# Slot counts and SBUF budget of the working tiles in the two-stream, four-layer graph network

A Trainium2 kernel in Tile, reviewed for correctness before it was run.

## The reference

~~~python
import numpy as np
import jax
import jax.numpy as jnp
def _softmax(x, axis=-1):
    return jax.nn.softmax(x, axis=axis)
def _gelu(x):
    return jax.nn.gelu(x, approximate=True)
def _silu(x):
    return jax.nn.silu(x)
def _sigmoid(x):
    return jax.nn.sigmoid(x)
def _layernorm(x, axis=-1, eps=1e-5):
    m = jnp.mean(x, axis=axis, keepdims=True)
    v = jnp.var(x, axis=axis, keepdims=True)
    return (x - m) / jnp.sqrt(v + eps)
def _scatter_add(tgt, idx, src, axis=0):
    return tgt.at[idx].add(src)
def _segment_sum(src, seg, n):
    return jax.ops.segment_sum(src, seg, n)
kernel_name = 'mk_adj_preln_d4_adj_128_a4db48'
def setup_inputs(seed: int = 0):
    np.random.seed(seed)
    _w = jnp.asarray
    def _rec_inputs():
        import jax
        import jax.numpy as jnp
        _gk = jax.random.key(seed)
        x = -0.0005207 + 1.001 * jax.random.normal(jax.random.fold_in(_gk, 1), (8, 2048, 128), jnp.float32)
        _a = jax.random.bernoulli(jax.random.fold_in(_gk, 2), 0.015625, (2048, 2048))
        _a = jnp.logical_or(_a, jnp.swapaxes(_a, -1, -2))
        _a = jnp.logical_or(_a, jnp.eye(2048, dtype=bool))
        adj = _a.astype(jnp.int32)
        return x, adj
    x, adj = _rec_inputs()
    def _L0_gnn_setup():
        import jax, jax.numpy as jnp
        import numpy as np
        NEG_BIG = -9000000000000000.0
        key = jax.random.key(seed)
        k1, k2, k3, k4 = jax.random.split(key, 4)
        B, N, C, D = (8, 2048, 128, 128)
        x = jax.random.normal(k1, (B, N, C), dtype=jnp.float32)
        adj = jax.random.randint(k2, (N, N), 0, 2, dtype=jnp.int32)
        W = jax.random.normal(k3, (D, C), dtype=jnp.float32) * (1.0 / np.sqrt(C))
        a = jax.random.normal(k4, (1, 2 * D), dtype=jnp.float32) * (1.0 / np.sqrt(2 * D))
        return {'x': x, 'adj': adj, 'W': W, 'a': a}
    _L0_gnn_all = _L0_gnn_setup()
    _L0_gnn_in = {k: v for k, v in _L0_gnn_all.items() if k in ('W', 'a', )}
    del _L0_gnn_all
    def _L1_gnn_setup():
        import jax, jax.numpy as jnp
        import numpy as np
        NEG_BIG = -9000000000000000.0
        LEAKY_SLOPE = 0.2
        key = jax.random.key(seed)
        k1, k2, k3, k4 = jax.random.split(key, 4)
        B, N, F_in, F_out = (8, 2048, 128, 128)
        h = jax.random.normal(k1, (B, N, F_in), dtype=jnp.float32)
        adj = jax.random.randint(k2, (N, N), 0, 2).astype(jnp.int32)
        W = jax.random.normal(k3, (F_in, F_out), dtype=jnp.float32) * 0.05
        a = jax.random.normal(k4, (2 * F_out,), dtype=jnp.float32) * 0.05
        return {'h': h, 'adj': adj, 'W': W, 'a': a}
    _L1_gnn_all = _L1_gnn_setup()
    _L1_gnn_in = {k: v for k, v in _L1_gnn_all.items() if k in ('W', 'a', )}
    del _L1_gnn_all
    def _L2_gnn_setup():
        import jax, jax.numpy as jnp
        import numpy as np
        NUM_HEADS = 4
        ALPHA = 0.2
        key = jax.random.key(seed)
        k1, k2 = jax.random.split(key)
        input_tensor = jax.random.normal(k1, (2, 4096, 128), dtype=jnp.float32)
        adj_matrix = jax.random.randint(k2, (4096, 4096), 0, 2, dtype=jnp.int32)
        return {'input_tensor': input_tensor, 'adj_matrix': adj_matrix}
    _L2_gnn_all = _L2_gnn_setup()
    _L2_gnn_in = {k: v for k, v in _L2_gnn_all.items() if k in ()}
    del _L2_gnn_all
    def _L3_gnn_setup():
        import jax, jax.numpy as jnp
        import numpy as np
        ALPHA = 0.2
        LN_EPS = 1e-05
        NEG_INF = -9000000000000000.0
        key = jax.random.key(seed)
        ks = jax.random.split(key, 6)
        B, N, Fin, Fout = (8, 2048, 128, 128)
        x = jax.random.normal(ks[0], (B, N, Fin), dtype=jnp.float32)
        adj = jax.random.randint(ks[1], (N, N), 0, 2, dtype=jnp.int32)
        W = jax.random.normal(ks[2], (Fin, Fout), dtype=jnp.float32) * 0.05
        a = jax.random.normal(ks[3], (2 * Fout, 1), dtype=jnp.float32) * 0.05
        node_weights = jax.random.normal(ks[4], (N,), dtype=jnp.float32)
        node_bias = jnp.zeros((N,), dtype=jnp.float32)
        ln_gamma = jnp.ones((Fout,), dtype=jnp.float32)
        ln_beta = jnp.zeros((Fout,), dtype=jnp.float32)
        return {'x': x, 'adj': adj, 'W': W, 'a': a, 'node_weights': node_weights, 'node_bias': node_bias, 'ln_gamma': ln_gamma, 'ln_beta': ln_beta}
    _L3_gnn_all = _L3_gnn_setup()
    _L3_gnn_in = {k: v for k, v in _L3_gnn_all.items() if k in ('W', 'a', 'node_weights', 'node_bias', 'ln_gamma', 'ln_beta', )}
    del _L3_gnn_all
    return {
        "x": x,
        "adj": adj,
        "L0_gnn_W": _L0_gnn_in["W"],
        "L0_gnn_a": _L0_gnn_in["a"],
        "L1_gnn_W": _L1_gnn_in["W"],
        "L1_gnn_a": _L1_gnn_in["a"],
        "L3_gnn_W": _L3_gnn_in["W"],
        "L3_gnn_a": _L3_gnn_in["a"],
        "L3_gnn_node_weights": _L3_gnn_in["node_weights"],
        "L3_gnn_node_bias": _L3_gnn_in["node_bias"],
        "L3_gnn_ln_gamma": _L3_gnn_in["ln_gamma"],
        "L3_gnn_ln_beta": _L3_gnn_in["ln_beta"],
    }
def reference(x, adj, L0_gnn_W, L0_gnn_a, L1_gnn_W, L1_gnn_a, L3_gnn_W, L3_gnn_a, L3_gnn_node_weights, L3_gnn_node_bias, L3_gnn_ln_gamma, L3_gnn_ln_beta):
    import jax
    import jax.numpy as jnp
    def _L0_gnn_ref(x, adj, W, a):
        import jax, jax.numpy as jnp
        import numpy as np
        NEG_BIG = -9000000000000000.0
        Wh = jnp.einsum('bnc,dc->bnd', x, W)
        D = Wh.shape[-1]
        a1, a2 = (a[0, :D], a[0, D:])
        f1 = Wh @ a1
        f2 = Wh @ a2
        e = jax.nn.leaky_relu(f1[:, :, None] + f2[:, None, :], negative_slope=0.2)
        e = jnp.where(adj[None] > 0, e, NEG_BIG)
        attention = jax.nn.softmax(e, axis=-1)
        h_prime = jnp.einsum('bij,bjd->bid', attention, Wh)
        return jax.nn.elu(h_prime)
    def _L1_gnn_ref(h, adj, W, a):
        import jax, jax.numpy as jnp
        import numpy as np
        NEG_BIG = -9000000000000000.0
        LEAKY_SLOPE = 0.2
        Wh = jnp.einsum('bnf,fo->bno', h, W)
        F_out = Wh.shape[-1]
        a_src, a_dst = (a[:F_out], a[F_out:])
        s_src = jnp.einsum('bnf,f->bn', Wh, a_src)
        s_dst = jnp.einsum('bnf,f->bn', Wh, a_dst)
        e = jax.nn.leaky_relu(s_src[:, :, None] + s_dst[:, None, :], negative_slope=LEAKY_SLOPE)
        masked = jnp.where(adj[None, :, :] > 0, e, NEG_BIG)
        attention = jax.nn.softmax(masked, axis=-1)
        h_prime = jnp.einsum('bij,bjf->bif', attention, Wh)
        return h_prime
    def _L2_gnn_ref(input_tensor, adj_matrix):
        import jax, jax.numpy as jnp
        import numpy as np
        NUM_HEADS = 4
        ALPHA = 0.2
        B, S, F = input_tensor.shape
        H = NUM_HEADS
        x = input_tensor.reshape(B, S, H, F // H)
        scores = jnp.einsum('bihk,bjhk->bhij', x, x)
        scores = jax.nn.leaky_relu(scores, negative_slope=ALPHA)
        scores = jnp.where(adj_matrix[None, None, :, :] == 0, -jnp.inf, scores)
        probs = jax.nn.softmax(scores, axis=-1)
        out = jnp.einsum('bhij,bjhk->bihk', probs, x)
        return out.reshape(B, S, F)
    def _L3_gnn_ref(x, adj, W, a, node_weights, node_bias, ln_gamma, ln_beta):
        import jax, jax.numpy as jnp
        import numpy as np
        ALPHA = 0.2
        LN_EPS = 1e-05
        NEG_INF = -9000000000000000.0
        x = x * node_weights[None, :, None] + node_bias[None, :, None] + x
        Fout = W.shape[1]
        h = jnp.einsum('bnf,fo->bno', x, W)
        mu = jnp.mean(h, axis=-1, keepdims=True)
        var = jnp.mean((h - mu) ** 2, axis=-1, keepdims=True)
        h = (h - mu) * jax.lax.rsqrt(var + LN_EPS) * ln_gamma + ln_beta
        residual = h
        a1, a2 = (a[:Fout, 0], a[Fout:, 0])
        s1 = h @ a1
        s2 = h @ a2
        e = jax.nn.leaky_relu(s1[:, :, None] + s2[:, None, :], negative_slope=ALPHA)
        attention = jnp.where(adj[None, :, :] > 0, e, NEG_INF)
        attention = jax.nn.softmax(attention, axis=-1)
        h_prime = jnp.einsum('bij,bjo->bio', attention, h) + residual
        return jax.nn.elu(h_prime)
    h = jnp.maximum(_layernorm(x, axis=-1), 0.0)
    x = x + _L0_gnn_ref(h, adj, L0_gnn_W, L0_gnn_a)
    h = jnp.maximum(_layernorm(x, axis=-1), 0.0)
    x = x + _L1_gnn_ref(h, adj, L1_gnn_W, L1_gnn_a)
    h = jnp.maximum(_layernorm(x, axis=-1), 0.0)
    x = x + _L2_gnn_ref(h, adj)
    h = jnp.maximum(_layernorm(x, axis=-1), 0.0)
    x = x + _L3_gnn_ref(h, adj, L3_gnn_W, L3_gnn_a, L3_gnn_node_weights, L3_gnn_node_bias, L3_gnn_ln_gamma, L3_gnn_ln_beta)
    return x
~~~

## The kernel before

This version deadlocked:

~~~text
DeadlockException: Deadlock detected!
Tile x_4295 (needed by I-4296, InstDMACopy from kernel.py::119) is waiting for a slot of tag 'x' (without tag= or offset=, a tile's tag is its name) of pool 'big' (bufs=2); all of that tag's slots are held by x_1154, x_174.
If the tiles on a line above must be live at the same time, raise bufs= for their tag or give some of them another tag.
  line 549, in kernel: with tile.TileContext(nc) as tc:
~~~

~~~python
from contextlib import ExitStack
import concourse.bass as bass
import concourse.tile as tile
from concourse import mybir
from concourse._compat import with_exitstack
from concourse.masks import make_identity
F32 = mybir.dt.float32
F32R = mybir.dt.float32r
BF16 = mybir.dt.bfloat16
I32 = mybir.dt.int32
U8 = mybir.dt.uint8
AF = mybir.ActivationFunctionType
OP = mybir.AluOpType
PSUM = bass.MemoryType.PSUM
P = 128
HEADS = 4
HD = 32
HE = HD + 1
SLOPE = 0.2
EPS = 1e-5
L2_SHIFT = -64.0
FAR = 2.0**53
LIMIT = 60.0
@with_exitstack
def adj_preln_d4(ctx: ExitStack, tc: tile.TileContext, x, adj, w0, a0, w1, a1, w3, a3,
                 node_w, node_b, gamma, beta, out):
    nc = tc.nc
    B, N, C = x.shape
    NB = N // P
    HB = NB // 2
    NG = NB // 4
    CE = C + 1
    assert B % 2 == 0 and C == P and N == 2048 and HEADS * HD == C
    const = ctx.enter_context(tc.tile_pool(name="const", bufs=1))
    prep = ExitStack()
    pw = prep.enter_context(tc.tile_pool(name="pw", bufs=1, space=PSUM)).tile([P, 512], F32, name="pw")
    ident = const.tile([P, P], F32, name="ident")
    make_identity(nc, ident)
    ident_h = const.tile([P, P], BF16, name="ident_h")
    nc.vector.tensor_copy(ident_h, ident)
    shift = const.tile([P, 1], F32, name="shift")
    nc.vector.memset(shift, L2_SHIFT)
    neg_half = const.tile([P, NB], F32, name="neg_half")
    nc.vector.memset(neg_half, -0.5)
    ones = const.tile([P, P], F32, name="ones")
    nc.vector.memset(ones, 1.0)
    def load(src, shape, name):
        t = const.tile(shape, F32, name=name)
        nc.scalar.dma_start(out=t, in_=src)
        return t
    w0_sb = load(w0, [P, C], "w0_sb")
    w1_sb = load(w1, [P, C], "w1_sb")
    w3_sb = load(w3, [P, C], "w3_sb")
    a0_sb = load(a0.rearrange("o (t p) -> p (o t)", p=P), [P, 2], "a0_sb")
    a1_sb = load(a1.rearrange("(t p) -> p t", p=P), [P, 2], "a1_sb")
    a3_sb = load(a3.rearrange("(t p) o -> p (t o)", p=P), [P, 2], "a3_sb")
    nw_sb = load(node_w.rearrange("(n p) -> p n", p=P), [P, NB], "nw_sb")
    nb_sb = load(node_b.rearrange("(n p) -> p n", p=P), [P, NB], "nb_sb")
    gamma_col = load(gamma.rearrange("(p o) -> p o", o=1), [P, 1], "gamma_col")
    beta_col = load(beta.rearrange("(p o) -> p o", o=1), [P, 1], "beta_col")
    gamma_sb = load(gamma.partition_broadcast(P), [P, C], "gamma_sb")
    beta_sb = load(beta.partition_broadcast(P), [P, C], "beta_sb")
    def transposed(src, name):
        nc.tensor.transpose(pw[:, :P], src, ident)
        t = const.tile([P, P], F32, name=name)
        nc.vector.tensor_copy(t, pw[:, :P])
        return t
    def projected(w_io, w_oi, a_sb, name):
        rhs = const.tile([P, C + 2], F32, name=f"rhs{name}")
        nc.vector.tensor_copy(rhs[:, :C], w_io)
        nc.tensor.matmul(pw[:, :2], lhsT=w_oi, rhs=a_sb, start=True, stop=True)
        nc.vector.tensor_copy(rhs[:, C:], pw[:, :2])
        return rhs
    rhs0 = projected(transposed(w0_sb, "w0_t"), w0_sb, a0_sb, "0")
    rhs1 = projected(w1_sb, transposed(w1_sb, "w1_t"), a1_sb, "1")
    ga = const.tile([P, 4], F32, name="ga")
    nc.vector.tensor_mul(ga[:, 0:2], a3_sb, gamma_col.to_broadcast([P, 2]))
    nc.vector.tensor_mul(ga[:, 2:4], a3_sb, beta_col.to_broadcast([P, 2]))
    rhs3 = projected(w3_sb, transposed(w3_sb, "w3_t"), ga[:, 0:2], "3")
    nc.tensor.matmul(pw[:, :4], lhsT=ones, rhs=ga, start=True, stop=True)
    tot3 = const.tile([P, 4], F32, name="tot3")
    nc.vector.tensor_copy(tot3, pw[:, :4])
    nw1_sb = const.tile([P, NB], F32, name="nw1_sb")
    nc.vector.tensor_scalar(nw1_sb, nw_sb, 1.0, None, op0=OP.add)
    beta2_sb = const.tile([P, C], F32, name="beta2_sb")
    nc.vector.tensor_scalar(beta2_sb, beta_sb, 2.0, None, op0=OP.mult)
    sq = const.tile([P, 6], F32, name="sq")
    for k, t in enumerate((rhs0[:, C:], rhs1[:, C:], ga[:, 0:2])):
        nc.vector.tensor_mul(sq[:, k * 2:k * 2 + 2], t, t)
    nc.tensor.matmul(pw[:, :6], lhsT=ones, rhs=sq, start=True, stop=True)
    far = const.tile([P, 8], F32, name="far")
    nc.vector.tensor_scalar(far[:, :6], pw[:, :6], (LIMIT * 0.5) ** 2 / C, None, op0=OP.is_le)
    nc.vector.tensor_mul(far[:, 6:8], tot3[:, 2:4], tot3[:, 2:4])
    nc.vector.tensor_scalar(far[:, 6:8], far[:, 6:8], (LIMIT * 0.5) ** 2, None, op0=OP.is_le)
    near = const.tile([P, 2], F32, name="near")
    nc.vector.tensor_reduce(near[:, 0:1], far, axis=mybir.AxisListType.X, op=OP.min)
    near_i = const.tile([P, 1], I32, name="near_i")
    nc.vector.tensor_copy(near_i, near[:, 0:1])
    prep.close()
    def run(ctx, general):
        stat = ctx.enter_context(tc.tile_pool(name="stat", bufs=2))
        big = ctx.enter_context(tc.tile_pool(name="big", bufs=2))
        held = ctx.enter_context(tc.tile_pool(name="held", bufs=1))
        psum = ctx.enter_context(tc.tile_pool(name="psum", bufs=1, space=PSUM))
        ps = psum.tile([P, 8, 512], F32, name="ps")
        SCORES = (6, 4, 2)
        SUMS = ((5, 6, 7), (2, 1, 0))
        turn = [0]
        def score_banks():
            turn[0] = (turn[0] + 1) % 3
            return SCORES[turn[0]]
        def z_tile():
            return big.tile([P, N], F32, tag="z", name="z", bufs=3)
        def half_tile(name):
            return big.tile([P, HB, C], F32, tag=name, name=name)
        X = {}
        def load_x(b):
            X[b] = big.tile([P, NB, C], F32, tag="x", name="x")
            nc.sync.dma_start(out=X[b], in_=x[b].rearrange("(n p) c -> p n c", p=P))
        load_x(0)
        edge_t = held.tile([P, NB, N], U8, name="edge_t")
        for i in range(NB):
            raw = big.tile([P, N], I32, tag="z", name="raw", bufs=3)
            nc.sync.dma_start(out=raw, in_=adj[i * P:(i + 1) * P, :])
            edge = big.tile([P, N], BF16, tag="hw", name="edge")
            nc.vector.tensor_scalar(edge, raw, 0.0, None, op0=OP.is_gt)
            lo = (i % 3) * 2
            pv = ps[:, lo:lo + 2, :].rearrange("p b t -> p (b t)").bitcast(BF16)
            pv = pv.rearrange("p (k t) -> p k t", t=P)
            for k in range(NB):
                nc.tensor.transpose(pv[:, k, :], edge[:, k * P:(k + 1) * P], ident_h)
            nc.scalar.copy(edge_t[:, :, i * P:(i + 1) * P], pv)
        hi_lo = held.tile([P, 2, N], F32R, name="hi_lo")
        lo_hi = held.tile([P, 2, N], F32R, name="lo_hi")
        hv = held.tile([P, NB, HEADS, HE], F32, name="hv")
        nc.gpsimd.memset(hv[:, :, :, HD:HE], 1.0)
        def moments_part(st, mv, block, n0, n1):
            for n in range(n0, n1):
                nc.vector.bn_stats(out=st[:, n, :], in_=block(n))
                nc.vector.bn_aggr(out=mv[:, n, :], in_=st[:, n, :])
        def moments_end(mv, name):
            var = stat.tile([P, NB], F32, tag="var", name=f"var{name}")
            nc.vector.tensor_scalar(var, mv[:, :, 1], EPS, None, op0=OP.add)
            rstd = stat.tile([P, NB], F32, tag=f"rstd{name}", name=f"rstd{name}")
            nc.gpsimd.tensor_tensor(out=rstd, in0=var, in1=neg_half, op=OP.pow)
            nmr = stat.tile([P, NB], F32, tag=f"nmr{name}", name=f"nmr{name}")
            nc.vector.scalar_tensor_tensor(nmr, mv[:, :, 0], -1.0, rstd, op0=OP.mult, op1=OP.mult)
            return rstd, nmr
        class Unit:
            def __init__(self, b, layer):
                self.b, self.layer = b, layer
            def begin(self, banks):
                b, layer = self.b, self.layer
                out = []
                def first():
                    if b not in X:
                        load_x(b)
                    self.xb = X[b]
                    self.st = stat.tile([P, NB, 6], F32, tag="st", name="stx")
                    self.mv = stat.tile([P, NB, 2], F32, tag="mv", name="mvx")
                def stats(q):
                    moments_part(self.st, self.mv, lambda n: self.xb[:, n, :], q * 4, q * 4 + 4)
                def end():
                    self.rstd, self.nmr = moments_end(self.mv, "x")
                    self.hw = [None, None]
                    if layer == 2:
                        self.h_t = big.tile([P, N], F32R, tag="h_t", name="h_hi", bufs=1)
                        self.l_t = big.tile([P, N], F32R, tag="y", name="h_lo")
                    else:
                        self.h_t = big.tile([P, N], F32, tag="h_t", name="h_t", bufs=1)
                        self.y = big.tile([P, NB, CE], F32, tag="y", name="y")
                        self.cr = stat.tile([P, 2, NB], F32, tag="cr", name="cr")
                def rows(q):
                    half = q // 2
                    if q % 2 == 0:
                        self.hw[half] = half_tile("hw")
                    for k in range(4):
                        n = q * 4 + k
                        h = self.hw[half][:, q % 2 * 4 + k, :]
                        nc.scalar.activation(h, self.xb[:, n, :], AF.Relu,
                                             scale=self.rstd[:, n:n + 1], bias=self.nmr[:, n:n + 1])
                def scaled(q):
                    for k in range(4):
                        n = q * 4 + k
                        h = self.hw[q // 2][:, q % 2 * 4 + k, :]
                        nc.vector.tensor_scalar(h, h, nw1_sb[:, n:n + 1], nb_sb[:, n:n + 1],
                                                op0=OP.mult, op1=OP.add)
                def kept(half):
                    nc.vector.tensor_copy(
                        hv[:, half * HB:(half + 1) * HB, :, :HD],
                        self.hw[half].rearrange("p n (h d) -> p n h d", d=HD))
                def turned(half):
                    lo = banks()
                    pv = ps[:, lo:lo + 2, :]
                    pk = pv.rearrange("p b (k t) -> p (b k) t", t=P)
                    for k in range(HB):
                        nc.tensor.transpose(pk[:, k, :], self.hw[half][:, k, :], ident)
                    flat = pv.rearrange("p b t -> p (b t)")
                    sl = slice(half * N // 2, (half + 1) * N // 2)
                    nc.scalar.copy(self.h_t[:, sl], flat)
                    if layer == 2:
                        nc.vector.tensor_sub(self.l_t[:, sl], flat, self.h_t[:, sl].bitcast(F32))
                def stacked():
                    hi, lo = self.h_t.bitcast(F32), self.l_t.bitcast(F32)
                    for head in range(HEADS):
                        pair, at = head // 2, head % 2 * 64
                        rows_ = slice(head * HD, (head + 1) * HD)
                        for t, first_, second in ((hi_lo, hi, lo), (lo_hi, lo, hi)):
                            tf = t.bitcast(F32)
                            nc.sync.dma_start(out=tf[at:at + HD, pair, :], in_=first_[rows_, :])
                            nc.sync.dma_start(out=tf[at + HD:at + 64, pair, :],
                                              in_=second[rows_, :])
                def project(q):
                    lo = banks()
                    pv = ps[:, lo:lo + 2, :].rearrange("p b (k c) -> p (b k) c", c=256)
                    rhs = {0: rhs0, 1: rhs1, 3: rhs3}[layer]
                    for k in range(4):
                        n = q * 4 + k
                        nc.tensor.matmul(pv[:, k, :C + 2], lhsT=self.h_t[:, n * P:(n + 1) * P],
                                         rhs=rhs, start=True, stop=True)
                    sl = slice(q * 4, q * 4 + 4)
                    if layer == 3:
                        if q == 0:
                            self.wh = big.tile([P, NB, C], F32, tag="wh", name="wh", bufs=1)
                            self.sraw = stat.tile([P, 2, NB], F32, tag="sraw", name="sraw")
                        nc.scalar.copy(self.wh[:, sl, :], pv[:, :, :C])
                        nc.vector.tensor_copy(self.sraw[:, :, sl],
                                              pv[:, :, C:C + 2].rearrange("p k c -> p c k"))
                        return
                    self.exps(pv[:, :, C], pv[:, :, C + 1], sl)
                    nc.vector.tensor_mul(self.y[:, sl, :C], pv[:, :, :C],
                                         self.y[:, sl, C:CE].to_broadcast([P, 4, C]))
                def norm_first():
                    self.st = stat.tile([P, NB, 6], F32, tag="st", name="sth")
                    self.mv = stat.tile([P, NB, 2], F32, tag="mv", name="mvh")
                def norm_stats(q):
                    moments_part(self.st, self.mv, lambda n: self.wh[:, n, :], q * 4, q * 4 + 4)
                def norm_end():
                    self.rstd3, self.nmr3 = rstd, nmr = moments_end(self.mv, "h")
                    s = stat.tile([P, 2, NB], F32, tag="s3", name="s3")
                    for k in range(2):
                        nc.vector.tensor_scalar(s[:, k, :], nmr, tot3[:, k:k + 1],
                                                tot3[:, 2 + k:3 + k], op0=OP.mult, op1=OP.add)
                        nc.vector.tensor_mul(self.sraw[:, k, :], self.sraw[:, k, :], rstd)
                    nc.vector.tensor_add(s, s, self.sraw)
                    self.exps(s[:, 0, :], s[:, 1, :], slice(0, NB))
                def normed(q):
                    for n in range(q * 4, q * 4 + 4):
                        nc.scalar.activation(self.wh[:, n, :], self.wh[:, n, :], AF.Identity,
                                             scale=self.rstd3[:, n:n + 1], bias=self.nmr3[:, n:n + 1])
                def weighted(q):
                    sl = slice(q * 4, q * 4 + 4)
                    nc.vector.tensor_mul(self.y[:, sl, :C], self.wh[:, sl, :],
                                         self.y[:, sl, C:CE].to_broadcast([P, 4, C]))
                def spread(half):
                    if half == 0:
                        self.r = big.tile([P, N], F32, tag="r", name="r")
                    which = 0 if general else 1
                    lo = banks()
                    pv = ps[:, lo:lo + 2, :]
                    pk = pv.rearrange("p b (k t) -> p (b k) t", t=P)
                    for k in range(HB):
                        n = half * HB + k
                        nc.tensor.transpose(pk[:, k, :], self.cr[:, which, n:n + 1].to_broadcast([P, P]), ident)
                    nc.scalar.copy(self.r[:, half * N // 2:(half + 1) * N // 2],
                                   pv.rearrange("p b t -> p (b t)"))
                def add(f, *a):
                    out.append(lambda: f(*a))
                add(first)
                for q in range(4):
                    add(stats, q)
                add(end)
                add(lambda: None)
                for q in range(3):
                    add(rows, q)
                    if layer == 3:
                        add(scaled, q)
                if layer == 2:
                    add(kept, 0)
                add(turned, 0)
                add(rows, 3)
                if layer == 3:
                    add(scaled, 3)
                add(lambda: None)
                if layer == 2:
                    add(kept, 1)
                add(turned, 1)
                if layer == 2:
                    add(stacked)
                    return out
                for q in range(4):
                    add(project, q)
                if layer == 3:
                    add(norm_first)
                    for q in range(4):
                        add(norm_stats, q)
                    add(norm_end)
                    add(lambda: None)
                    for q in range(4):
                        add(normed, q)
                        if q:
                            add(weighted, q - 1)
                    add(weighted, 3)
                add(spread, 0)
                add(spread, 1)
                return out
            def exps(self, s1, s2, sl):
                if general:
                    nc.gpsimd.memset(self.y[:, sl, C], 1.0)
                    nc.scalar.mul(self.cr[:, 0, sl], s2, 1.0 / FAR)
                    nc.scalar.copy(self.cr[:, 1, sl], s1)
                    return
                nc.scalar.activation(self.y[:, sl, C], s2, AF.Exp, scale=SLOPE)
                nc.scalar.activation(self.cr[:, 0, sl], s2, AF.Exp, scale=1.0 - SLOPE)
                nc.scalar.activation(self.cr[:, 1, sl], s1, AF.Exp, scale=SLOPE - 1.0)
            def out_first(self, half, later):
                layer = self.layer
                xs = X[self.b][:, half * HB:(half + 1) * HB, :]
                r = stat.tile([P, HB], F32, tag="rs", name="rs")
                a = half_tile("oa") if layer != 1 else None
                e = half_tile("oe") if layer == 0 else None
                for g in range(3):
                    i0, i1 = g * 3, min(g * 3 + 3, HB)
                    acc = ps[:, SUMS[half][g], :(i1 - i0) * CE].rearrange("p (k c) -> p k c", c=CE)
                    nc.vector.reciprocal(r[:, i0:i1], acc[:, :, C])
                    for i in range(i0, i1):
                        o = acc[:, i - i0, :C]
                        if layer == 1:
                            nc.vector.scalar_tensor_tensor(xs[:, i, :], o, r[:, i:i + 1], xs[:, i, :],
                                                           op0=OP.mult, op1=OP.add)
                        elif layer == 0:
                            nc.scalar.activation(e[:, i, :], o, AF.Exp, scale=r[:, i:i + 1])
                            nc.scalar.activation(a[:, i, :], o, AF.Relu, scale=r[:, i:i + 1])
                        else:
                            nc.scalar.activation(a[:, i, :], o, AF.Copy, scale=r[:, i:i + 1])
                if layer == 0:
                    later(8.0, lambda: self.out_elu(xs, a, e))
                elif layer == 3:
                    later(6.0, lambda: self.out_norm(half, xs, a, later))
            def out_norm(self, half, xs, a, later):
                nc.vector.tensor_add(a, a, self.wh[:, half * HB:(half + 1) * HB, :])
                nc.vector.tensor_mul(a, a, gamma_sb[:, None, :].to_broadcast([P, HB, C]))
                nc.vector.tensor_add(a, a, beta2_sb[:, None, :].to_broadcast([P, HB, C]))
                e = half_tile("oe")
                nc.scalar.activation(e, a, AF.Exp)
                nc.scalar.activation(a, a, AF.Relu)
                def last():
                    self.out_elu(xs, a, e)
                    lo = half * HB * P
                    nc.sync.dma_start(
                        out=out[self.b, lo:lo + HB * P, :].rearrange("(n p) c -> p n c", p=P),
                        in_=xs)
                    if half == 1:
                        del X[self.b]
                later(6.0, last)
            def out_elu(self, xs, a, e):
                nc.vector.scalar_tensor_tensor(xs, e, 1.0, xs, op0=OP.min, op1=OP.add)
                nc.vector.scalar_tensor_tensor(xs, a, -1.0, xs, op0=OP.add, op1=OP.add)
        class Gat(Unit):
            steps = NB
            us = 4.0
            def front(self, s):
                half, jj = divmod(s, HB)
                z = z_tile().rearrange("p (j t) -> p j t", j=2)
                sl = slice(half * N // 2, (half + 1) * N // 2)
                for j in range(2):
                    jb = jj * 2 + j
                    nc.vector.scalar_tensor_tensor(z[:, j, :], self.r[:, sl],
                                                   self.cr[:, 0, jb:jb + 1], edge_t[:, jb, sl],
                                                   op0=OP.max, op1=OP.mult)
                self.z = getattr(self, "z", {})
                self.z[s] = z
            def back(self, s, later):
                half, jj = divmod(s, HB)
                z = self.z.pop(s)
                for j in range(2):
                    jb = jj * 2 + j
                    for i in range(HB):
                        k = i % 3
                        nc.tensor.matmul(ps[:, SUMS[half][i // 3], k * CE:(k + 1) * CE],
                                         lhsT=z[:, j, i * P:(i + 1) * P], rhs=self.y[:, jb, :],
                                         start=(jb == 0 and k == 0), stop=(jb == NB - 1),
                                         skip_group_check=True)
                if jj == HB - 1:
                    self.out_first(half, later)
        class FarGat(Unit):
            steps = NB
            us = 20.0
            def front(self, i):
                pass
            def back(self, i, later):
                raw = big.tile([P, N], I32, tag="z", name="raw", bufs=3)
                nc.sync.dma_start(out=raw, in_=adj[i * P:(i + 1) * P, :])
                none = z_tile()
                nc.vector.tensor_scalar(none, raw, 0.0, -1.0, op0=OP.is_le, op1=OP.mult)
                z = z_tile()
                top = stat.tile([P, 1], F32, tag="top", name="top")
                nc.vector.tensor_tensor_reduce(out=z, in0=self.r, in1=none, scale=FAR,
                                               scalar=-3.0e38, op0=OP.add, op1=OP.max, accum_out=top)
                s1 = self.cr[:, 1, i:i + 1]
                t = stat.tile([P, 4], F32, tag="t", name="t")
                nc.vector.tensor_add(t[:, 0:1], top, s1)
                nc.vector.scalar_tensor_tensor(t[:, 1:2], t[:, 0:1], SLOPE, t[:, 0:1],
                                               op0=OP.mult, op1=OP.max)
                nc.vector.tensor_sub(t[:, 2:3], s1, t[:, 1:2])
                nc.vector.scalar_tensor_tensor(t[:, 3:4], s1, SLOPE, t[:, 1:2],
                                               op0=OP.mult, op1=OP.subtract)
                nc.scalar.activation(none, z, AF.Exp, scale=SLOPE, bias=t[:, 3:4])
                nc.scalar.activation(z, z, AF.Exp, bias=t[:, 2:3])
                nc.vector.tensor_max(z, z, none)
                zt = none.rearrange("p (k t) -> p k t", t=P)
                for half in range(2):
                    pv = ps[:, 3:5, :]
                    pk = pv.rearrange("p b (k t) -> p (b k) t", t=P)
                    for k in range(HB):
                        lo = (half * HB + k) * P
                        nc.tensor.transpose(pk[:, k, :], z[:, lo:lo + P], ident)
                    nc.scalar.copy(none[:, half * N // 2:(half + 1) * N // 2],
                                   pv.rearrange("p b t -> p (b t)"))
                half, i = divmod(i, HB)
                k = i % 3
                for jb in range(NB):
                    nc.tensor.matmul(ps[:, SUMS[half][i // 3], k * CE:(k + 1) * CE],
                                     lhsT=zt[:, jb, :], rhs=self.y[:, jb, :],
                                     start=(jb == 0 and k == 0), stop=(jb == NB - 1),
                                     skip_group_check=True)
                if i == HB - 1:
                    self.out_first(half, later)
        class Heads(Unit):
            steps = NG * NB
            us = 2.7
            def front(self, s):
                g, jb = divmod(s, NB)
                z = z_tile().rearrange("p (h t) -> p h t", h=HEADS)
                ts, js = slice(g * 512, (g + 1) * 512), slice(jb * P, (jb + 1) * P)
                for pair in range(2):
                    lo = score_banks()
                    for rhs in (hi_lo, lo_hi):
                        for h in range(2):
                            rows = slice(h * 64, (h + 1) * 64)
                            nc.tensor.matmul(ps[:, lo + h, :], lhsT=hi_lo[rows, pair, js],
                                             rhs=rhs[rows, pair, ts],
                                             start=rhs is hi_lo, stop=rhs is lo_hi)
                    nc.scalar.activation(z[:, pair * 2:pair * 2 + 2, :], ps[:, lo:lo + 2, :], AF.Exp,
                                         bias=shift)
                nc.vector.tensor_mul(z, z, edge_t[:, jb, None, ts].to_broadcast([P, HEADS, 512]))
                self.z = getattr(self, "z", {})
                self.z[s] = z
            def back(self, s, later):
                g, jb = divmod(s, NB)
                z = self.z.pop(s)
                for pair in range(2):
                    for h in range(2):
                        nc.tensor.matmul(ps[h * 64:h * 64 + HE, pair, :],
                                         lhsT=hv[:, jb, pair * 2 + h, :], rhs=z[:, pair * 2 + h, :],
                                         start=(jb == 0), stop=(jb == NB - 1))
                    if jb == NB - 1:
                        o_t = big.tile([P, 512], F32, tag="o_t", name="o_t")
                        nc.scalar.copy(o_t, ps[:, pair, :])
                        later(2.6, lambda o_t=o_t, pair=pair: self.out(g, pair, o_t))
            def out(self, g, pair, o_t):
                lo = score_banks()
                pv = ps[:, lo, :].rearrange("p (k e) -> p k e", k=4)
                for k in range(4):
                    nc.tensor.transpose(pv[:, k, :], o_t[:, k * P:(k + 1) * P], ident)
                pv = pv.rearrange("p k (h e) -> p k h e", h=2)
                r = stat.tile([P, 4, 2, 1], F32, tag="r2", name="r2")
                nc.vector.reciprocal(r, pv[:, :, :, HD:HE])
                o = big.tile([P, 4, 2, HD], F32, tag="o", name="o")
                nc.vector.tensor_mul(o, pv[:, :, :, :HD], r.to_broadcast([P, 4, 2, HD]))
                xs = X[self.b][:, g * 4:g * 4 + 4, pair * 64:(pair + 1) * 64]
                nc.vector.tensor_add(xs, xs, o.rearrange("p k h d -> p k (h d)"))
        streams = [[(Heads if layer == 2 else FarGat if general else Gat)(b, layer)
                    for b in range(k, B, 2) for layer in range(4)] for k in range(2)]
        units = [streams[0][0]]
        for n in range(len(streams[0])):
            units += streams[0][n + 1:n + 2] + streams[1][n:n + 1]
        waiting = []
        def later(us, f):
            waiting.append([us, f])
        def pass_time(us):
            for w in list(waiting):
                w[0] -= us
                if w[0] <= 0:
                    waiting.remove(w)
                    w[1]()
        def flush():
            while waiting:
                waiting.pop(0)[1]()
        AHEAD = 2
        for piece in units[0].begin(lambda: 3):
            piece()
        for n, u in enumerate(units):
            nxt = units[n + 1] if n + 1 < len(units) else None
            overlaps = nxt is not None and nxt.b != u.b
            pieces = []
            if overlaps:
                pieces = nxt.begin(score_banks if u.layer == 2 else (lambda: 3))
            total, done = len(pieces), 0
            room = u.steps - 4
            if n == 0:
                for s in range(AHEAD):
                    u.front(s)
            for s in range(u.steps):
                if s + AHEAD < u.steps:
                    u.front(s + AHEAD)
                elif overlaps and not (u.layer != 2 and nxt.layer == 2):
                    nxt.front(s + AHEAD - u.steps)
                elif overlaps and s == u.steps - 1:
                    turn[0] = 2
                    nxt.front(0)
                u.back(s, later)
                while done < total and done < total * (s + 1) / room:
                    pieces[done]()
                    done += 1
                pass_time(u.us)
            if overlaps and u.layer != 2 and nxt.layer == 2:
                nxt.front(1)
            if nxt is not None and not overlaps:
                flush()
                for piece in nxt.begin(score_banks if u.layer == 2 else (lambda: 3)):
                    piece()
                for s in range(AHEAD):
                    nxt.front(s)
        flush()
    ok = nc.values_load(near_i[0:1, 0:1], min_val=0, max_val=1)
    with tc.If(ok > 0) as arm:
        with ExitStack() as inner:
            inner.enter_context(tc.manual_schedule(engines={
                mybir.EngineType.PE, mybir.EngineType.Activation, mybir.EngineType.DVE}))
            run(inner, False)
    with arm.Else():
        with ExitStack() as inner:
            run(inner, True)
_INS = ["x", "adj", "L0_gnn_W", "L0_gnn_a", "L1_gnn_W", "L1_gnn_a", "L3_gnn_W", "L3_gnn_a",
        "L3_gnn_node_weights", "L3_gnn_node_bias", "L3_gnn_ln_gamma", "L3_gnn_ln_beta"]
def kernel(**inputs):
    import numpy as _np
    import concourse.bacc as _bacc
    from concourse.bass_utils import run_bass_kernel_spmd as _run
    nc = _bacc.Bacc("TRN2", target_bir_lowering=False, num_devices=1)
    arrays, args = {}, []
    for name in _INS:
        a = _np.ascontiguousarray(inputs[name])
        arrays[f"in_{name}_dram"] = a
        args.append(nc.dram_tensor(f"in_{name}_dram", a.shape, mybir.dt.from_np(a.dtype),
                                   kind="ExternalInput").ap())
    args.append(nc.dram_tensor("out_0_dram", inputs["x"].shape, F32, kind="ExternalOutput").ap())
    with tile.TileContext(nc) as tc:
        adj_preln_d4(tc, *args)
    r = _run(nc, [arrays], core_ids=[0])
    return r.results[0]["out_0_dram"]
~~~

## The change

The kernel runs two batch streams interleaved, so one unit's prologue overlaps another unit's main loop. The change gives the residual tile `x` a third slot, so a new batch can load while a finished batch is still writing its result and a third is mid-layer. To pay for the extra 8 KiB per partition, `beta_sb` is doubled in place instead of into a second constant. The small output tile `o` of the head layer drops to one slot.

~~~diff
--- before.py
+++ after.py
@@ -81,10 +81,9 @@
     tot3 = const.tile([P, 4], F32, name="tot3")
     nc.vector.tensor_copy(tot3, pw[:, :4])
     nw1_sb = const.tile([P, NB], F32, name="nw1_sb")
     nc.vector.tensor_scalar(nw1_sb, nw_sb, 1.0, None, op0=OP.add)
-    beta2_sb = const.tile([P, C], F32, name="beta2_sb")
-    nc.vector.tensor_scalar(beta2_sb, beta_sb, 2.0, None, op0=OP.mult)
+    nc.vector.tensor_scalar(beta_sb, beta_sb, 2.0, None, op0=OP.mult)
     sq = const.tile([P, 6], F32, name="sq")
     for k, t in enumerate((rhs0[:, C:], rhs1[:, C:], ga[:, 0:2])):
         nc.vector.tensor_mul(sq[:, k * 2:k * 2 + 2], t, t)
     nc.tensor.matmul(pw[:, :6], lhsT=ones, rhs=sq, start=True, stop=True)
@@ -114,9 +113,9 @@
         def half_tile(name):
             return big.tile([P, HB, C], F32, tag=name, name=name)
         X = {}
         def load_x(b):
-            X[b] = big.tile([P, NB, C], F32, tag="x", name="x")
+            X[b] = big.tile([P, NB, C], F32, tag="x", name="x", bufs=3)
             nc.sync.dma_start(out=X[b], in_=x[b].rearrange("(n p) c -> p n c", p=P))
         load_x(0)
         edge_t = held.tile([P, NB, N], U8, name="edge_t")
         for i in range(NB):
@@ -339,9 +338,9 @@
                     later(6.0, lambda: self.out_norm(half, xs, a, later))
             def out_norm(self, half, xs, a, later):
                 nc.vector.tensor_add(a, a, self.wh[:, half * HB:(half + 1) * HB, :])
                 nc.vector.tensor_mul(a, a, gamma_sb[:, None, :].to_broadcast([P, HB, C]))
-                nc.vector.tensor_add(a, a, beta2_sb[:, None, :].to_broadcast([P, HB, C]))
+                nc.vector.tensor_add(a, a, beta_sb[:, None, :].to_broadcast([P, HB, C]))
                 e = half_tile("oe")
                 nc.scalar.activation(e, a, AF.Exp)
                 nc.scalar.activation(a, a, AF.Relu)
                 def last():
@@ -465,9 +464,9 @@
                     nc.tensor.transpose(pv[:, k, :], o_t[:, k * P:(k + 1) * P], ident)
                 pv = pv.rearrange("p k (h e) -> p k h e", h=2)
                 r = stat.tile([P, 4, 2, 1], F32, tag="r2", name="r2")
                 nc.vector.reciprocal(r, pv[:, :, :, HD:HE])
-                o = big.tile([P, 4, 2, HD], F32, tag="o", name="o")
+                o = big.tile([P, 4, 2, HD], F32, tag="o", name="o", bufs=1)
                 nc.vector.tensor_mul(o, pv[:, :, :, :HD], r.to_broadcast([P, 4, 2, HD]))
                 xs = X[self.b][:, g * 4:g * 4 + 4, pair * 64:(pair + 1) * 64]
                 nc.vector.tensor_add(xs, xs, o.rearrange("p k h d -> p k (h d)"))
         streams = [[(Heads if layer == 2 else FarGat if general else Gat)(b, layer)
~~~

## The check

The check is the build for the chip, then a run in the instruction-level simulator with its race detector on. The run must end, and the outputs must be finite and agree with the reference within bounds. The ways it can end:

A. it passes
B. a data race: two accesses to the same memory (SBUF, PSUM or DRAM) that nothing orders, a PSUM bank conflict among them
C. a semaphore race: a wait that different increments can meet, or an increment or clear that is not ordered with a wait and can change what the wait sees
D. deadlock or hang: instructions wait on each other for ever, whether the build finds the cycle, the simulator stops, or the run times out
E. NaN or inf turns up in an output or on the way
F. wrong values: finite, but they differ from the reference by more than the check allows
G. a read of memory that was never written or still holds another tile's data, or an access out of bounds
H. the build refuses the kernel: no space, an operand or instruction that the hardware rules do not allow, or a check of the builder such as low-precision accumulation
I. the chip stops the program with an error

## The review, before the run

**Slots of `x`, the reason for the change.** The units run (0,0) (0,1) (1,0) (0,2) (1,1) (0,3) (1,2) (2,0) (1,3) (2,1) (3,0) and so on.
- `load_x(2)` is the first piece of (2,0), issued at step 0 of (1,2).
- Batch 0 then still owes `out_norm` (end of step 0) and `last` (step 3). PE, ACT and DVE keep code order, so two slots could not work. With three, x0, x1 and x2 are live.
- `load_x(3)` comes at step 0 of (2,1), with x1 pending and x2 live. x0 went back at step 3 of (1,2).
- The pattern repeats for every later batch and never needs a fourth slot.

**Other tags, counted in code order, since the old error may have hidden a second one.**
- `z` (3): `front(s+2)` precedes `back(s)`, so three are live. In the Else arm, `nxt.front(0)` precedes the last `FarGat.back`. There `raw` dies before `z` is written, leaving the head tile, `none` and `z`.
- `wh` (1): the second half of (0,3) is last read in `out_norm` at step 0 of (1,2). (1,3) writes it during (2,0).
- `y`, `r`, `cr` (2): current unit plus next. `l_t` ends at `stacked`.
- `h_t` (1): finished by `project` or `stacked`.
- `oa`, `oe` (2): at most one is carried into the next unit, released by step 3.
- `o_t` (2): both are consumed at the step that makes them, since 2.6 is below 2.7.
- `o` (now 1): written by `tensor_mul` and read by the next DVE `tensor_add`. The next `tensor_mul` follows in DVE order, so there is no cycle.

**Space, the place deserving least trust.** Bytes per partition, padded to 32:
- const 7648.
- stat 2 × 1280 = 2560.
- held 32768 + 16384 + 16384 + 8448 = 73984.
- big: z 24576, x 24576, hw 8192, h_t 8192, y 16512, wh 8192, r 16384, oa 8192, oe 8192, o_t 4096, o 1024. Sum 128128.

The total is 212320. The Else arm adds `top` and `t`, giving 212448. Without the two savings the total would be 213856, which is over. The margin holds a few small framework constants but little more.

**`beta_sb` in place.** Its only reader besides the doubling is `out_norm`; `ga` uses `beta_col`. The doubling runs once, before the branch. Attention rows sum to 1, so gamma·(att·hn + hn) + 2·beta is right.

**Residual order across units.** The second half of (2,0) leaves `out_elu` pending with 8.0 − 4.0 = 4.0. It runs at the end of step 0 of (1,3). Only `first` and `stats(0)` of (2,1) precede it, and those read half 0. Under a head unit, `out_elu` runs at step 1 and the first `stats` at step 3. Layer 1 writes `xs` directly.

**PSUM.** Under `Gat`, sums use banks 5–7 and then 2–0, while the next prologue stays in 3–4. Under `Heads`, sums use 0–1 and all else rotates over 2–7. The start flag is set only for `jb == 0 and k == 0`. Per the skill's PSUM page this clears the whole bank's bits, so k = 1, 2 overwrite at jb = 0 and accumulate afterwards. `o_t` copies partitions 33–63 and 97–127, which hold finite values from the adjacency transposes and earlier sums; the columns used exclude them.

**Held tiles.** `hi_lo`, `lo_hi` and `hv` are rewritten only while a non-head unit runs, after the previous head unit. The dependency tracker orders these accesses.

**Numerics.** max(exp(.8·s2), exp(−.8·s1))·exp(.2·s2) equals the leaky softmax weight up to a row factor. Scores in layer 2 lie in 0 to 128 because h is non-negative and comes from a layer norm over 128 channels, so the shift of 64 is safe. The self edge keeps every sum positive. The norms of these weights pass the `far` test, so the fast arm runs.

Chances: A 0.79, B 0.03, C 0.01, D 0.06, E 0.01, F 0.03, G 0.01, H 0.05, I 0.01.

Forecast: A

## The result

The version passed the check. It also gave the right result on a Trainium2 chip.

## Why

**The slots of `x`.** The earlier version stopped in the build: tag `x` had `bufs=2`, both slots were held, and the third tile's DMA from `load_x` had no place. In a run's code order the third `load_x` is batch 2. It is the first piece of unit (2,0), issued at step 0 of unit (1,2).

In the fast arm the rest of the cycle can be read off.
- Waiter: the load of batch 2, at step 0 of (1,2). Its first DVE reader, `stats(0)`, comes at step 3, since 20 pieces over `room` = 60 put the second piece there. Pieces run before `pass_time`.
- Holder: batch 0. Its `out_norm` runs at the end of step 0 (6.0 − 4.0 − 2.7 < 0). Its `last` runs at the end of step 3 (6.0 − 3 × 2.7 < 0).

`tc.manual_schedule` names DVE, so DVE keeps code order. `bn_stats` of batch 2 stands before `out_elu` of batch 0 and waits for the load. The load waits for a slot that batch 0 frees only after `out_elu`.

With `bufs=3` the load takes a slot at once. Batch 0 then ends at step 3, before `load_x(3)` at step 0 of (2,1). At that point batch 1 is pending, batch 2 is live and batch 3 takes the freed slot. Later batches repeat this, so three is enough. The deadlock with two and the pass with three decide it.

**Space.** The third slot costs 8192 bytes per partition. The hand count is 212320 bytes (212448 with the Else arm's `top` and `t`), against about 212992 usable by the skill's SBUF page. Dropping `beta2_sb` gives 512 bytes and `bufs=1` on `o` gives 1024. By this count, 213856 bytes without them would not fit. That variant was not run; the pass shows only that the present sum fits.

**One slot for `o`.** The `tensor_mul` into `o` is followed by the `tensor_add` that reads it, both on DVE. The next `tensor_mul` stands later in DVE order, so its wait looks backward. Deferring that `tensor_add` with `later`, past the next call of `out`, would close a cycle with one slot (not run).

**`beta_sb` doubled in place.** Its only other reader is `out_norm`, and the doubling stands once, before `tc.If`. Inside `out_norm` it would double at every call. The inputs set `ln_beta` to zeros, so the value check could not see this.

**Residual timing, outside the change but tight.** `later(8.0, ...)` of layer 0's second half loses 4.0 at the last step of (2,0) and 4.0 at step 0 of (1,3). It reaches exactly zero, and `w[0] <= 0` lets it run. `stats(2)` of (2,1), which reads that half, comes at step 1. A delay of 9.0 would put `out_elu` after it: correctly ordered accesses, wrong statistics (not run).

**Sums that share a bank.** `start=(jb == 0 and k == 0)` clears the bank's bits once. The k = 1 and 2 groups then overwrite at jb = 0 and add afterwards. In `Gat`, a start for every k would clear k = 0's bits, and jb = 1 would overwrite its first term (not run).

**Not settled.** The message does not name the arm in which the build stopped. If its numbers (174, 1154, 4295) count on through the kernel, they point to the fast arm, which comes first in the code and whose head units alone issue over 6000 matmuls. Nothing printed shows which arm the check executed. By the weights' scales the fast one is expected, which would leave the Else arm built but not exercised.

## On a chip

The stated result includes a right output on a Trainium2 chip, so for these inputs that question is closed. Still open are inputs that send the kernel into the arm not taken here (the Else arm, if the fast one ran) and a nonzero `ln_beta`: this rests on the code and the reference's setup, and no run of either is shown. The skill's PSUM page adds that data and written-bits persist from earlier kernels on a chip; the simulator, by contrast, starts from NaN. Here each accumulation bank is opened by a matmul with `start`.

## The review in hindsight

The forecast was right. The deciding step was the count "With three, x0, x1 and x2 are live", followed by "x0 went back at step 3 of (1,2)", which shows that `load_x(3)` finds a free slot. The byte count then spoke against the other serious risk, that the third slot would not fit; the pass closed it.

Three things are thin. "PE, ACT and DVE keep code order, so two slots could not work" names the rule but not the pair of instructions that close the cycle. The pair is `stats(0)` of batch 2 and `out_elu` of batch 0, both at step 3 of (1,2), with the piece before `pass_time`. The code gives that order only to the arm under `manual_schedule`.

On `beta_sb`, the algebra is sound, but the review did not note that `ln_beta` is all zeros in `setup_inputs`. The comparison of values therefore cannot tell whether the doubling is right. The review found the residual timing safe but did not say that 8.0 − 4.0 − 4.0 lands exactly on zero.

## What to carry to other kernels

When a slot count is raised to cure a deadlock, walk the units in code order and list the live tiles at each new load, including those whose last read is deferred to a later unit; under a fixed engine order, when no slot is free, a reader of the new tile placed on the same engine before a remaining use of the tile whose slot it needs closes a cycle. Then add up the bytes per partition of every pool, since a larger tag may have to be paid for elsewhere. Check also whether the test inputs can show a mistake in each edited value: a parameter that is all zeros cannot show a wrong factor.
